# A change to a kernel

A Trainium2 kernel in raw Bass. Each change is traced through the code before it is run; then its result is given, and at the end why.

## The inputs

From the reference program:

~~~python
kernel_name = 'mk_lm_tower_d1_tok_ids1024_r4_347945'
~~~

The reference program's inputs, by name, type and shape:

~~~text
x: int32 [64, 256]
L0_tok_embed_table: float32 [32768, 256]
L0_attn_Wf: float32 [256, 256]
L0_attn_Wi: float32 [256, 256]
L0_attn_Wh: float32 [256, 256]
L0_ffn_fast_b: float32 [16, 16]
L0_ffn_w_fc: float32 [1024, 256]
L0_ffn_w_proj: float32 [256, 1024]
L0_ffn_u: float32 [1024, 16]
L0_ffn_v: float32 [16, 256]
L0_ffn_gate: float32 []
~~~

## The kernel

This version passes the check below. Parts that the changes do not touch are left out, as marked.

~~~python
from contextlib import ExitStack
import concourse.bass as bass
from concourse import mybir
ALU = mybir.AluOpType
ACT = mybir.ActivationFunctionType
AX = mybir.AxisListType.X
F32 = mybir.dt.float32
F16 = mybir.dt.float16
BF16 = mybir.dt.bfloat16
I32 = mybir.dt.int32
P = 128
SEQS, T = 64, 256
D = 256
V = 32768
HID = 1024
R = 16
CHUNK = 512
N = SEQS * T // CHUNK
TILES = CHUNK // P
KD = D // P
FC = HID // P
EPS = 1e-5
FMAX = 3.4028234663852886e38
# ... lines 24 to 27 left out
FIRST_LOOP, LAST_LOOP = 3, N - 4
def build(nc, ids, table, wf, wi, wh, fast_b, w_fc, w_proj, u, v, gate, out):
    ctx = ExitStack()
    with ctx:
        def sb(name, shape, dt=F32):
            return ctx.enter_context(nc.sbuf_tensor(name, shape, dt))
        def sem(name):
            return ctx.enter_context(nc.semaphore(name))
        ident = sb("ident", [P, P])
        w_hi = sb("w_hi", [P, KD, 6, P], F16)
        w_lo = sb("w_lo", [P, KD, 6, P], F16)
        w_back = sb("w_back", [P, 6])
        fc_t = sb("fc_t", [P, KD, HID], BF16)
        low_a = sb("low_a", [P, KD, P], F16)
        low_u = sb("low_u", [P, HID], F16)
        relu_scale = sb("relu_scale", [P, FC])
        proj_t = sb("proj_t", [P, FC, D], BF16)
        proj_scale = sb("proj_scale", [P, D])
        minus_half = sb("minus_half", [P, TILES])
# ... lines 47 to 54 stand in the diff
        moments = [sb(f"moments{k}", [P, TILES, 2]) for k in range(2)]
# ... lines 56 to 63 stand in the diff
        cand_lin = sb("cand_lin", [P, KD, CHUNK])
        cand = sb("cand", [P, KD, CHUNK])
        value = sb("value", [P, KD, CHUNK])
        hid = sb("hid", [P, KD, CHUNK])
        low = sb("low", [P, CHUNK], F16)
        relu = sb("relu", [P, 2, 2, CHUNK])
        sq = sb("sq", [P, 2, 2, CHUNK])
        sq_hi = sb("sq_hi", [P, FC, CHUNK], F16)
        sq_lo = sb("sq_lo", [P, FC, CHUNK], F16)
        y_sb = sb("y_sb", [P, TILES, D])
        out_sb = sb("out_sb", [P, 2, TILES, D])
        ids_sb = sb("ids_sb", [P, P], I32)
        ids_f = sb("ids_f", [P, 4, P])
        w_raw = sb("w_raw", [P, 6, D])
# ... lines 78 to 80 left out
        fc_raw = sb("fc_raw", [P, FC, D])
        fc_a = sb("fc_a", [P, FC, D])
        fc_b = sb("fc_b", [P, FC, D], BF16)
# ... lines 84 to 93 left out
        u_hi = sb("u_hi", [P, FC, R], F16)
# ... lines 95 to 107 left out
        v_sb = sb("v_sb", [R, D])
        fb_sb = sb("fb_sb", [R, R])
        fb_t = sb("fb_t", [R, R])
        a_sb = sb("a_sb", [R, D])
        a_sq = sb("a_sq", [R, D])
        a_ss = sb("a_ss", [R, 1])
        a_norm = sb("a_norm", [R, 1])
        a_pow = sb("a_pow", [R, 1], I32)
        a_inv = sb("a_inv", [R, 1])
        a_nb = sb("a_nb", [R, P])
        plus_half = sb("plus_half", [R, 1])
        ones = sb("ones", [P, P])
        a_hi = sb("a_hi", [P, KD, R], F16)
        turned = ctx.enter_context(nc.psum_tensor("turned", [P, 1024], F32))
        y_ps = ctx.enter_context(nc.psum_tensor("y_ps", [P, TILES, D], F32))
# ... lines 123 to 129 stand in the diff
        ids_in, w_in, fc_in, pj_in, low_in = (sem(x) for x in ("ids_in", "w_in", "fc_in", "pj_in", "low_in"))
        blank_ready, ident_ready, consts_ready = sem("blank_ready"), sem("ident_ready"), sem("consts_ready")
        dve_chain = sem("dve_chain")
        ids_turned, idx_ready, ids_masked = sem("ids_turned"), sem("idx_ready"), sem("ids_masked")
        w_scaled, w_turned, w_hi_ready, w_lo_ready = (sem(x) for x in ("w_scaled", "w_turned", "w_hi_ready", "w_lo_ready"))
        fb_turned, fb_ready, a_ready, a_copied, a_summed, a_rooted, a_scaled, a_turned, low_a_ready = (sem(x) for x in (
            "fb_turned", "fb_ready", "a_ready", "a_copied", "a_summed", "a_rooted", "a_scaled", "a_turned", "low_a_ready"))
        anorm_spread, bound_set, bound_spread, u_ready, u_turned, u_copied = (sem(x) for x in (
            "anorm_spread", "bound_set", "bound_spread", "u_ready", "u_turned", "u_copied"))
        abs_summed, u_scaled, diag_ready, scales_set = (sem(x) for x in (
# ... lines 140 to 159 stand in the diff
        value_ready = sem("value_ready")
        scanned = sem("scanned")
        hid_turned = sem("hid_turned")
        h1_ready = sem("h1_ready")
        low_done = sem("low_done")
        low_hi_ready = sem("low_hi_ready")
        low_ready = sem("low_ready")
        fc_done = sem("fc_done")
        relu_ready = sem("relu_ready")
        sq_ready = sem("sq_ready")
        sq_hi_ready = sem("sq_hi_ready")
        sq_lo_ready = sem("sq_lo_ready")
# ... lines 172 to 175 left out
        def wait(eng, s, count):
            if not isinstance(count, int) or count > 0:
                eng.wait_ge(s, count)
        def pass_on(eng, passed, n):
            if not isinstance(n, int):
                eng.sem_inc(passed, 1)
        def steps(eng, step):
            for n in range(FIRST_LOOP):
                step(n, n // 2, n % 2)
            with eng.Fori(0, (LAST_LOOP + 1 - FIRST_LOOP) // 2) as i:
                step(i * 2 + FIRST_LOOP, i + FIRST_LOOP // 2, FIRST_LOOP % 2)
                step(i * 2 + FIRST_LOOP + 1, i + (FIRST_LOOP + 1) // 2, (FIRST_LOOP + 1) % 2)
            for n in range(LAST_LOOP + 1, N + 1):
# ... lines 189 to 194 stand in the diff
            sp.dma_start(ids_sb[:, :], ids.rearrange("b (h p) -> (b h) p", p=P)).then_inc(ids_in, 16)
            for g, w in enumerate((wf, wi, wh)):
                sp.dma_start(w_raw[:, 2 * g:2 * g + 2, :], w.rearrange("(h p) d -> p h d", p=P)).then_inc(w_in, 16)
            sp.dma_start(v_sb[:, :], v[:, :]).then_inc(low_in, 16)
            sp.dma_start(fb_sb[:, :], fast_b[:, :]).then_inc(low_in, 16)
            sp.dma_start(gate_sb[:, :], gate.partition_broadcast(P)).then_inc(low_in, 16)
# ... lines 201 to 207 stand in the diff
                first = sp.snap(m * CHUNK) if not isinstance(m, int) else m * CHUNK
                sp.wait_ge(out_ready, m + 1)
                sp.dma_start(out[bass.ds(first, CHUNK), :].rearrange("(j p) d -> p j d", p=P),
                             out_sb[:, even, :, :]).then_inc(stored[even], 16)
            steps(sp, step)
            for s in stored:
                sp.wait_ge(s, 16 * (N // 2))
        @block.gpsimd
        def _(pool):
            pool.memset(ident[:, :], 0.0).then_inc(blank_ready, 1)
            pool.memset(minus_half[:, :], -0.5).then_inc(consts_ready, 1)
            pool.memset(plus_half[:, :], 0.5).then_inc(consts_ready, 1)
            pool.memset(ones[:, :], 1.0).then_inc(consts_ready, 1)
            pool.wait_ge(blank_ready, 1)
# ... lines 222 to 228 stand in the diff
                pool.tensor_copy(idx_now[:, par, :], idx_all[:, bass.ds(c * TILES, TILES)]).then_inc(idx_set, 1)
                pool.wait_ge(raw_cleared, c + 1)
                pool.wait_ge(idx_set, c + 1)
                pass_on(pool, pool_passed, c)
                for j in range(TILES):
                    pool.indirect_dma_start(
                        rows_raw[:, par, j, :], None, table,
                        bass.IndirectOffsetOnAxis(ap=idx_now[:, par, j:j + 1], axis=0),
                        bounds_check=V - 1, oob_is_err=False).then_inc(gathered[par], 16)
            def root(k, c):
                pool.wait_ge(moments_ready[k], TILES * (c + 1))
                pass_on(pool, pool_passed, c)
                pool.tensor_scalar(var_eps[k][:, :], moments[k][:, :, 1], EPS, None, ALU.add)\
# ... lines 242 to 254 left out
            def step(n, h, par):
                m = n - 1
                first = isinstance(n, int) and n == 1
                if known_below(n, N - 1) and not first:
                    root(0, n + 1)
                if isinstance(n, int) and n == 0:
# ... lines 261 to 264 left out
                if known_below(n, N):
                    for e in range(KD):
                        pool.wait_ge(cand_ready, 2 * n + e + 1)
                        wait(pool, scanned, 4 * (n - 1) + 2 * e + 2)
# ... lines 269 to 271 left out
                if isinstance(n, int) and n == 0:
                    root(1, n)
                    pool.wait_ge(u_scaled, 1)
                    pool.tensor_tensor(u_diag[:, :, :], ident[:, :].unsqueeze(1).to_broadcast([P, FC, P]),
                                       u_inv[:, :].unsqueeze(2).to_broadcast([P, FC, P]), ALU.mult)\
                        .then_inc(diag_ready, 1)
                if first:
                    root(0, n + 1)
                if known_below(n, N - 3) and not (isinstance(n, int) and n == 0):
                    clear(n + 3, 1 - par)
                    gather(n + 3, 1 - par)
                if not isinstance(n, int) or 0 < n < N:
                    root(1, n)
                if not isinstance(n, int) or n > 0:
                    wait(pool, stored[1 - par], (h if par else h - 1) * 16)
                    pool.wait_ge(h1_ready, m + 1)
                    pool.wait_ge(y_scaled, m + 1)
                    pool.tensor_tensor(out_sb[:, 1 - par, :, :], y_sb[:, :, :], h1[:, 1 - par, :, :], ALU.add)\
                        .then_inc(out_ready, 1)
            steps(pool, step)
        @block.scalar
        def _(act):
            act.wait_ge(fc_in, 16)
            for g in range(FC):
                act.activation(fc_a[:, g, :], fc_raw[:, g, :], ACT.Abs, accum_out=fc_s[:, 0, g:g + 1])\
                    .then_inc(abs_summed, 1)
            for b in range(3):
                act.wait_ge(w_turned, b + 1)
                act.activation(w_hi[:, :, :, :].rearrange("p k g e -> p (k g e)")[:, b * 512:(b + 1) * 512],
                               bank[b][:, :], ACT.Copy).then_inc(w_hi_ready, 1)
            act.wait_ge(pj_in, 16)
            for k in range(KD):
# ... lines 304 to 311 stand in the diff
                wait(act, fc_done, FC * m)
                act.activation(low[:, :], bank[0][:, :], ACT.Copy).then_inc(low_hi_ready, 1)
            def copy_fc(b):
                k, g = divmod(4 * b, FC)
                act.wait_ge(fc_turned, b + 1)
                act.activation(fc_t[:, k, g * P:(g + 4) * P], fc_area[b], ACT.Copy).then_inc(fc_copied, 1)
            def copy_proj(b):
                act.wait_ge(pj_turned, b + 1)
                act.activation(proj_t[:, 2 * b:2 * b + 2, :], y_ps[:, 2 * (b % 2):2 * (b % 2) + 2, :], ACT.Copy)\
                    .then_inc(pj_copied, 1)
            def step(n, h, par):
# ... lines 323 to 333 stand in the diff
                                (forget, ACT.Sigmoid, 0.0), (inp, ACT.Sigmoid, 0.0),
                                (cand_sig, ACT.Sigmoid, 0.0), (cand_lin, ACT.Identity, 0.5))):
                            g = min(q, 2)
                            act.wait_ge(gate_done, 6 * n + 3 * e + g + 1)
                            if q == 0:
                                wait(act, scanned, 4 * (n - 1) + 2 * e + 2)
                            if q == 1:
                                wait(act, value_ready, 2 * (n - 1) + e + 1)
                            if q >= 2:
# ... lines 343 to 350 stand in the diff
                            if isinstance(n, int) and (n, e, q) == (0, 0, 1):
                                act.wait_ge(a_ready, 1)
# ... lines 353 to 359 stand in the diff
                                    copy_fc(b)
                elif back:
                    low_high(m)
                if isinstance(n, int) and n == 1:
                    for b in range(2, 4):
                        copy_fc(b)
                    for b in range(2):
                        act.wait_ge(u_turned, b + 1)
                        act.activation(low_u[:, b * 512:(b + 1) * 512], y_half[b], ACT.Copy)\
                            .then_inc(u_copied, 1)
                for p in range(FC // 2):
                    if back:
                        for f in (2 * p, 2 * p + 1):
                            act.wait_ge(fc_done, FC * m + f + 1)
                            wait(act, sq_ready, 4 * m + p - 1)
                            act.activation(relu[:, p % 2, f % 2, :], bank[fc_bank[f]][:, :], ACT.Relu,
                                           scale=relu_scale[:, f:f + 1]).then_inc(relu_ready, 1)
                        act.wait_ge(relu_ready, FC * m + 2 * p + 2)
# ... lines 378 to 389 stand in the diff
            pe.wait_ge(ident_ready, 1)
            pe.wait_ge(ids_masked, 1)
            pe.transpose(y_ps[:, 0, 0:P], ids_f[:, 3, :], ident[:, :]).then_inc(ids_turned, 1)
            pe.wait_ge(w_scaled, 1)
            for b in range(3):
                for q in range(4):
                    k, g = divmod(4 * b + q, 6)
                    ins = pe.transpose(bank[b][:, q * P:(q + 1) * P], w_raw[:, g, k * P:(k + 1) * P], ident[:, :])
                ins.then_inc(w_turned, 1)
            def low_rank_product(p):
                if p == 0:
                    pe.wait_ge(low_in, 64)
                    pe.transpose(y_ps[0:R, 2, 32:32 + R], fb_sb[:, :], ident[0:R, 0:R]).then_inc(fb_turned, 1)
                if p == 1:
                    pe.wait_ge(fb_ready, 1)
                    pe.matmul(y_ps[0:R, 1, :], fb_t[:, :], v_sb[:, :], start=True, stop=True).then_inc(a_ready, 1)
                if p == 5:
                    pe.wait_ge(a_scaled, 2)
                    for k in range(KD):
                        pe.transpose(y_ps[:, 2, 64 + k * R:64 + (k + 1) * R], a_sb[:, k * P:(k + 1) * P],
# ... lines 410 to 423 stand in the diff
            def spread_proj_scale():
                pe.wait_ge(scales_set, KD)
                for k in range(KD):
                    ins = pe.matmul(y_ps[:, 3, k * P:(k + 1) * P], pj_b[:, k, :], ident[:, :], start=True, stop=True)
                ins.then_inc(pj_spread, 1)
            def turn_fc(b):
                if b >= 2:
                    pe.wait_ge(fc_copied, b - 1)
                for q in range(4):
                    k, g = divmod(4 * b + q, FC)
                    ins = pe.matmul(fc_area[b][:, q * P:(q + 1) * P], fc_b[:, g, k * P:(k + 1) * P], u_diag[:, g, :],
                                    start=True, stop=True)
                ins.then_inc(fc_turned, 1)
            def turn_u():
                for b in range(2):
                    pe.wait_ge(u_ready, b + 1)
                    for q in range(4):
                        ins = pe.transpose(y_half[b][:, q * P:(q + 1) * P],
                                           u_parts[:, 4 * b + q, :, :, :, :].rearrange("p a b c r -> p (a b c r)"),
                                           ident[:, :])
                    ins.then_inc(u_turned, 1)
            def turn_proj(b):
                pe.wait_ge(pj_ready, KD)
                if b < 2:
                    pe.wait_ge(u_copied, 2)
                else:
                    pe.wait_ge(pj_copied, b - 1)
                for f in range(2):
                    for k in range(KD):
                        ins = pe.transpose(y_ps[:, 2 * (b % 2) + f, k * P:(k + 1) * P],
# ... lines 454 to 461 stand in the diff
                    pe.wait_ge(gate_taken, 8 * n + 1)
# ... lines 463 to 478 stand in the diff
                            wait(pe, relu_ready, FC * (n - 2) + (6, 7, 8, 5)[p])
                            if isinstance(n, int) and n == 1:
                                pe.wait_ge(gate_taken, 8)
                            if isinstance(n, int) and n == 0:
                                pe.wait_ge(w_lo_ready, 3)
                        else:
                            pe.wait_ge(gate_taken, 8 * n + (2, 4)[p - 4])
# ... lines 486 to 516 stand in the diff
                    for b in range(2, 4):
                        turn_fc(b)
                    turn_u()
                    pe.wait_ge(fc_copied, 4)
                    pe.wait_ge(u_copied, 2)
                    pe.wait_ge(u_ready, 2)
                for f in range(FC):
                    if back:
                        if f == 1:
                            pe.wait_ge(low_ready, m + 1)
                            pe.wait_ge(low_hi_ready, m + 1)
                        elif f > 3:
                            pe.wait_ge(relu_ready, FC * m + f - 3)
                        elif front:
                            pe.wait_ge(gate_taken, 8 * n + (5, 0, 6, 8)[f])
                        else:
# ... lines 533 to 562 stand in the diff
                        pe.wait_ge(pj_copied, 4)
                    for f in range(FC):
                        if f % 2 == 0:
                            pe.wait_ge(sq_hi_ready, 4 * m + f // 2 + 1)
                            pe.wait_ge(sq_lo_ready, 4 * m + f // 2 + 1)
                        for j in range(TILES):
                            for part in (sq_hi, sq_lo):
                                ins = pe.matmul(y_ps[:, j, :], part[:, f, j * P:(j + 1) * P], proj_t[:, f, :],
                                                start=(f == 0 and j % 2 == 0 and part is sq_hi),
                                                stop=(f == FC - 1 and part is sq_lo), skip_group_check=True)
                    ins.then_inc(y_done, 1)
            steps(pe, step)
        @block.vector
        def _(dve):
            chain = [0]
            def mark(ins):
                chain[0] += 1
                return ins.then_inc(dve_chain, 1)
# ... lines 581 to 587 left out
            mark(dve.tensor_tensor(ids_f[:, 0, :], ids_f[:, 0, :], ids_f[:, 1, :], ALU.add))
# ... lines 589 to 593 left out
            mark(dve.scalar_tensor_tensor(ids_f[:, 1, :], ids_f[:, 0, :], -float(V), ids_f[:, 2, :], ALU.add, ALU.mult))
            settle()
            dve.tensor_scalar(ids_f[:, 3, :], ids_f[:, 1, :], float(V), None, ALU.add).then_inc(ids_masked, 1)
# ... lines 597 to 600 left out
            settle()
            mark(dve.tensor_scalar(w_max[:, :], w_max[:, :], 2.0 ** -60, None, ALU.max))
            settle()
            mark(dve.tensor_scalar(w_pow[:, :], w_max[:, :].bitcast(I32), EXPONENT, None, ALU.bitwise_and))
            settle()
            mark(dve.tensor_scalar(w_back[:, :], w_pow[:, :].bitcast(F32), 1 / W_TOP, None, ALU.mult))
            settle()
            mark(dve.reciprocal(w_inv[:, :], w_back[:, :]))
            settle()
            for g in range(6):
                ins = mark(dve.tensor_scalar(w_raw[:, g, :], w_raw[:, g, :], w_inv[:, g:g + 1], None, ALU.mult))
            settle()
            dve.tensor_copy(w_max[:, 0:1], w_inv[:, 0:1]).then_inc(w_scaled, 1)
# ... lines 614 to 626 stand in the diff
                dve.wait_ge(stats_ready[k], TILES * (c + 1))
                pass_on(dve, dve_passed, c)
                for j in range(TILES):
# ... lines 630 to 642 stand in the diff
                mark(dve.tensor_scalar(a_norm[:, :], a_norm[:, :], 2.0 ** -60, None, ALU.max))
                settle()
                mark(dve.tensor_scalar(a_pow[:, :], a_norm[:, :].bitcast(I32), EXPONENT, None, ALU.bitwise_and))
                settle()
                mark(dve.reciprocal(a_inv[:, :], a_pow[:, :].bitcast(F32)))
                settle()
                dve.wait_ge(consts_ready, 3)
                dve.wait_ge(a_copied, 1)
                dve.tensor_scalar(a_sb[:, :], a_sb[:, :], a_inv[:, :], LOW_TOP, ALU.mult, ALU.mult).then_inc(a_scaled, 1)
                dve.tensor_scalar(a_nb[:, :], ones[0:R, :], a_pow[:, :].bitcast(F32), None, ALU.mult).then_inc(a_scaled, 1)
            def split_low_rank():
                dve.wait_ge(a_turned, KD)
                a_cols = y_ps[:, 2, 64:64 + KD * R].rearrange("p (k r) -> p k r", k=KD)
                mark(dve.tensor_copy(a_hi[:, :, :], a_cols))
                settle()
                low_av = low_a[:, :, :].rearrange("p k (s a u r) -> p k s a u r", s=2, a=2, u=2)
                for s in range(2):
                    for q in range(2):
                        mark(dve.tensor_copy(low_av[:, :, s, 0, q, :], a_hi[:, :, :]))
                        mark(dve.tensor_tensor(low_av[:, :, s, 1, q, :], a_cols, a_hi[:, :, :], ALU.subtract))
                settle()
                dve.tensor_copy(a_nb[:, 0:1], a_inv[:, :]).then_inc(low_a_ready, 1)
            def over_rank(column):
                return column.unsqueeze(2).to_broadcast([P, FC, R])
            def halve_scales(scales, summed, width):
                dve.wait_ge(abs_summed, summed)
                mark(dve.tensor_scalar(scales[:, 0, :], scales[:, 0, :], 1 / width, 1e-5, ALU.mult, ALU.max))
# ... lines 670 to 676 left out
            def make_ternary(weights, below, scales, ternary, parts, ready):
                settle()
                for g in range(parts):
                    dve.scalar_tensor_tensor(ternary[:, g, :], weights[:, g, :], scales[:, 1, g:g + 1],
                                             below[:, g, :], ALU.is_gt, ALU.subtract).then_inc(ready, 1)
            def scale_u():
                dve.wait_ge(anorm_spread, 1)
# ... lines 684 to 689 left out
                mark(dve.tensor_reduce(u_sum[:, :], u_0[:, :, :], AX, ALU.add, apply_absolute_value=True))
# ... lines 691 to 695 left out
                mark(dve.scalar_tensor_tensor(bound[:, :], fc_s[:, 0, :], 256.0, bound[:, :], ALU.mult, ALU.add))
# ... lines 697 to 709 left out
            def split_u():
# ... lines 711 to 716 left out
                for q in range(4):
                    mark(dve.tensor_copy(u_parts[:, :, q // 2, q % 2, 0, :], u_hi[:, :, :]))
                    mark(dve.tensor_tensor(u_parts[:, :, q // 2, q % 2, 1, :], u_1[:, :, :], u_hi[:, :, :], ALU.subtract))
                settle()
                dve.tensor_copy(bound_2[:, :], bound_1[:, :]).then_inc(u_ready, 1)
            def set_output_scales():
# ... lines 723 to 725 left out
                mark(dve.tensor_reduce(bound_2[:, :], y_ps[:, 2, P:D], AX, ALU.max))
# ... lines 727 to 738 left out
            halve_scales(fc_s, FC, D)
            mark_below(fc_raw, fc_a, fc_s, range(2))
            guard(0, 64, 0)
            guard_sum(0, 0)
            dve.wait_ge(h0_ready, 1)
            measure(0, 0, h0[:, 0, :, :])
            for b in range(3):
                dve.wait_ge(w_hi_ready, b + 1)
                whole = [w[:, :, :, :].rearrange("p k g e -> p (k g e)")[:, b * 512:(b + 1) * 512] for w in (w_hi, w_lo)]
                dve.tensor_tensor(whole[1], bank[b][:, :], whole[0], ALU.subtract).then_inc(w_lo_ready, 1)
            normalise(0, 0, h0[:, 0, :, :])
            guard(1, 64, 1)
            guard_sum(1, 1)
            x_low(0, 0)
            def step(n, h, par):
# ... lines 754 to 762 stand in the diff
                    measure(0, n + 1, h0[:, 1 - par, :, :])
                if known_below(n, N - 1) and not first:
                    measure_next()
                if isinstance(n, int) and n == 0:
# ... lines 767 to 774 stand in the diff
                    dve.tensor_tensor(cand[:, e, :], cand_lin[:, e, :], cand_sig[:, e, :], ALU.max)\
                        .then_inc(cand_ready, 1)
                def scan(e):
                    dve.wait_ge(value_ready, 2 * n + e + 1)
                    wait(dve, hid_turned, n)
                    for s in range(CHUNK // T):
                        at = slice(s * T, (s + 1) * T)
                        dve.tensor_tensor_scan(hid[:, e, at], forget[:, e, at], value[:, e, at], 0.5,
                                               ALU.mult, ALU.add).then_inc(scanned, 1)
                if front:
                    candidate(0)
                if isinstance(n, int) and n == 0:
                    scale_low_rank()
                elif first:
                    split_u()
                elif known_below(n, N - 1) and not first:
# ... lines 791 to 796 stand in the diff
                        .then_inc(low_ready, 1)
                if known_below(n, N - 2):
                    guard(n + 2, 64 * (h + 2), par)
                if first:
                    set_output_scales()
                if front:
                    candidate(1)
                if isinstance(n, int) and n == 0:
                    x_low(0, 1)
                if first:
                    mark_below(pj_raw, pj_a, pj_s, range(KD))
                if front:
                    scan(1)
                if isinstance(n, int) and n == 0:
                    split_low_rank()
                if first:
                    make_ternary(pj_raw, pj_a, pj_s, pj_raw, KD, pj_ready)
                    measure_next()
                    normalise(0, n + 1, h0[:, 1 - par, :, :])
                for p in range(FC // 2):
                    if back:
                        dve.wait_ge(sq_ready, 4 * m + p + 1)
                        wait(dve, y_done, m)
                        dve.tensor_copy(sq_hi[:, 2 * p:2 * p + 2, :], sq[:, p % 2, :, :]).then_inc(sq_hi_ready, 1)
# ... lines 821 to 828 stand in the diff
                    wait(dve, out_ready, n - 1)
                    dve.tensor_tensor(h1[:, par, :, :], turned_rows, h0[:, par, :, :], ALU.add).then_inc(h1_ready, 1)
                    dve.wait_ge(h1_ready, n + 1)
                    measure(1, n, h1[:, par, :, :])
                if known_below(n, N - 2):
# ... lines 834 to 839 stand in the diff
                    spread_scales()
                if back:
                    dve.wait_ge(y_done, m + 1)
                    wait(dve, out_ready, m)
                    dve.wait_ge(u_ready, 2)
                    dve.tensor_tensor(y_sb[:, :, :], y_ps[:, :, :],
                                      proj_scale[:, :].unsqueeze(1).to_broadcast([P, TILES, D]), ALU.mult)\
                        .then_inc(y_scaled, 1)
            steps(dve, step)
def kernel(x, L0_tok_embed_table, L0_attn_Wf, L0_attn_Wi, L0_attn_Wh, L0_ffn_fast_b, L0_ffn_w_fc, L0_ffn_w_proj,
           L0_ffn_u, L0_ffn_v, L0_ffn_gate):
    import numpy as np
# ... lines 852 to 862 left out
    out = nc.dram_tensor("out", (SEQS * T, D), F32, kind="ExternalOutput").ap()
    build(nc, *aps, out)
    result = run_bass_kernel_spmd(nc, [arrays], core_ids=[0])
    return result.results[0]["out"].reshape(SEQS, T, D)
~~~

## The check

Each version is built for the chip and then run in the instruction-level simulator with its race detector on. The run must end, and the outputs must be finite and agree with the reference within bounds. A version can fail by a data race, a semaphore race, a deadlock, NaN or inf, wrong values, a read of memory that it has not written, or a refusal by the build. The simulator fills memory that was never written with NaN and refuses most reads of bytes that still belong to an earlier tile. The race detector takes semaphore waits and drains, with what follows from them, as order. Queue order serves between TensorE's matmuls and transposes, except in the row-tile case below; on another engine it does not order a compute instruction's write after an earlier compute instruction's read, whatever the distance. It also counts as data races, when nothing orders them, two engines on one PSUM bank and 32-partition quadrant, reads included; two matmuls from different row tiles of one tiling mode into one bank and quadrant; and two Pool instructions in which different Q7 cores both read or both write the same 16 partitions, the cores being counted from each operand's start partition. A wait on an engine's compute instruction covers its earlier compute instructions. Most reads of SBUF or PSUM bytes last written under another tensor's name are refused, padding included.

## Change 1, to the kernel above

~~~diff
--- before.py
+++ after.py
@@ -47,8 +47,7 @@
         idx_all = sb("idx_all", [P, N * TILES], I32)
         idx_now = sb("idx_now", [P, 2, TILES], I32)
         rows_raw = sb("rows_raw", [P, 2, TILES, D])
-        rows_pos = sb("rows_pos", [P, TILES, D])
-        rows_neg = sb("rows_neg", [P, TILES, D])
+        rows_fin = sb("rows_fin", [P, TILES, D])
         h0 = sb("h0", [P, 2, TILES, D])
         h1 = sb("h1", [P, 2, TILES, D])
         stats = [sb(f"stats{k}", [P, TILES, 6]) for k in range(2)]
@@ -56,8 +55,8 @@
         var_eps = [sb(f"var_eps{k}", [P, TILES]) for k in range(2)]
         rstd = [sb(f"rstd{k}", [P, TILES]) for k in range(2)]
         normed = [sb(f"normed{k}", [P, TILES, D]) for k in range(2)]
-        x_hi = [sb(f"x_hi{k}", [P, KD, CHUNK], F16) for k in range(2)]
-        x_lo = [sb(f"x_lo{k}", [P, KD, CHUNK], F16) for k in range(2)]
+        x_rows = [sb(f"x_rows{k}", [P, 2, TILES, D], F16) for k in range(2)]
+        x_cols = [sb(f"x_cols{k}", [P, 2 - k, 2, TILES, KD, P], F16) for k in range(2)]
         forget = sb("forget", [P, KD, CHUNK])
         inp = sb("inp", [P, KD, CHUNK])
         cand_sig = sb("cand_sig", [P, KD, CHUNK])
@@ -123,7 +122,6 @@
         bank = [ctx.enter_context(nc.psum_tensor(f"bank{k}", [P, CHUNK], F32)) for k in range(4)]
         gate_bank = (0, 1, 2, 3, 1, 2)
         fc_bank = (3, 0, 1, 2, 3, 0, 1, 2)
-        turned_cols = turned[:, :].rearrange("p (k t) -> p k t", k=KD)
         y_half = [y_ps[:, 2 * b:2 * b + 2, :].rearrange("p j d -> p (j d)") for b in range(2)]
         fc_area = [turned[:, 512 * (b % 2):512 * (b % 2 + 1)] for b in range(4)]
         turned_rows = turned[:, :].rearrange("p (j d) -> p j d", j=TILES)
@@ -140,20 +138,20 @@
             "abs_summed", "u_scaled", "diag_ready", "scales_set"))
         fc_ready, fc_turned, fc_copied, pj_ready, pj_turned, pj_copied, pj_spread = (sem(x) for x in (
             "fc_ready", "fc_turned", "fc_copied", "pj_ready", "pj_turned", "pj_copied", "pj_spread"))
-        pool_passed, dve_passed = sem("pool_passed"), sem("dve_passed")
+        pool_passed, dve_passed, sp_passed = sem("pool_passed"), sem("dve_passed"), sem("sp_passed")
         raw_cleared = sem("raw_cleared")
         idx_set = sem("idx_set")
         gathered = [sem("gathered_even"), sem("gathered_odd")]
-        raw_split = sem("raw_split")
+        raw_bounded = sem("raw_bounded")
         h0_ready = sem("h0_ready")
         stats_ready = [sem("stats_ready0"), sem("stats_ready1")]
         moments_ready = [sem("moments_ready0"), sem("moments_ready1")]
         var_ready = [sem("var_ready0"), sem("var_ready1")]
         rstd_ready = [sem("rstd_ready0"), sem("rstd_ready1")]
         normed_ready = [sem("normed_ready0"), sem("normed_ready1")]
-        x_turned = [sem("x_turned0"), sem("x_turned1")]
         x_hi_ready = [sem("x_hi_ready0"), sem("x_hi_ready1")]
         x_lo_ready = [sem("x_lo_ready0"), sem("x_lo_ready1")]
+        x_landed = [sem("x_landed0"), sem("x_landed1")]
         gate_done = sem("gate_done")
         gate_taken = sem("gate_taken")
         cand_ready = sem("cand_ready")
@@ -189,6 +187,8 @@
                 step(n, n // 2, n % 2)
         def known_below(n, limit):
             return not isinstance(n, int) or n < limit
+        def x_part(k, par, part):
+            return x_cols[k][:, par, part, :, :, :]
         block = ctx.enter_context(nc.Block())
         @block.sync
         def _(sp):
@@ -201,7 +201,21 @@
             sp.dma_start(u_raw[:, :, :], u.rearrange("(g p) r -> p g r", p=P)).then_inc(low_in, 16)
             sp.dma_start(fc_raw[:, :, :], w_fc.rearrange("(g p) d -> p g d", p=P)).then_inc(fc_in, 16)
             sp.dma_start(pj_raw[:, :, :], w_proj.rearrange("(g p) f -> p g f", p=P)).then_inc(pj_in, 16)
+            def turn_rows(k, c, par):
+                for part, ready in enumerate((x_hi_ready[k], x_lo_ready[k])):
+                    sp.wait_ge(ready, c + 1)
+                    pass_on(sp, sp_passed, c)
+                    sp.dma_start_transpose(x_part(k, par, part).rearrange("p j k t -> p (j k) t"),
+                                           x_rows[k][:, part, :, :].rearrange("p j d -> p (j d)"))\
+                        .then_inc(x_landed[k], 16)
+            turn_rows(0, 0, 0)
             def step(n, h, par):
+                if known_below(n, N - 1):
+                    wait(sp, gate_done, 6 * n)
+                    turn_rows(0, n + 1, 1 - par)
+                if known_below(n, N):
+                    wait(sp, fc_done, FC * n)
+                    turn_rows(1, n, 0)
                 if isinstance(n, int) and n == 0:
                     return
                 m, even = n - 1, 1 - par
@@ -222,7 +236,7 @@
             pool.affine_select(out=ident[:, :], in_=ident[:, :], compare_op=ALU.not_equal, fill=1.0, base=0,
                                pattern=[[-1, P]], channel_multiplier=1).then_inc(ident_ready, 1)
             def clear(c, par):
-                wait(pool, raw_split, 2 * (c - 1))
+                wait(pool, h0_ready, c - 1)
                 pass_on(pool, pool_passed, c)
                 pool.memset(rows_raw[:, par, :, :], 0.0).then_inc(raw_cleared, 1)
             def gather(c, par):
@@ -304,8 +318,9 @@
                 act.activation(pj_a[:, k, :], pj_raw[:, k, :], ACT.Abs, accum_out=pj_s[:, 0, k:k + 1])\
                     .then_inc(abs_summed, 1)
             def x_high(k, c):
-                act.wait_ge(x_turned[k], c + 1)
-                act.activation(x_hi[k][:, :, :], turned_cols, ACT.Copy).then_inc(x_hi_ready[k], 1)
+                act.wait_ge(normed_ready[k], TILES * (c + 1))
+                wait(act, x_landed[k], 32 * c)
+                act.activation(x_rows[k][:, 0, :, :], normed[k][:, :, :], ACT.Copy).then_inc(x_hi_ready[k], 1)
             x_high(0, 0)
             def low_high(m):
                 act.wait_ge(low_done, m + 1)
@@ -323,11 +338,6 @@
                 m = n - 1
                 front = known_below(n, N)
                 back = not isinstance(n, int) or n > 0
-                def columns():
-                    wait(act, fc_done, FC * m)
-                    x_high(1, m)
-                if back and not front:
-                    columns()
                 if front:
                     for e in range(KD):
                         for q, (dst, func, bias) in enumerate((
@@ -343,8 +353,6 @@
                                 wait(act, cand_ready, 2 * (n - 1) + e + 1)
                             act.activation(dst[:, e, :], bank[gate_bank[3 * e + g]][:, :], func, bias=bias,
                                            scale=w_back[:, 2 * g + e:2 * g + e + 1]).then_inc(gate_taken, 1)
-                            if back and (e, q) == (0, 1):
-                                columns()
                             if isinstance(n, int) and (n, e, q) == (0, 0, 0):
                                 act.wait_ge(fb_turned, 1)
                                 act.activation(fb_t[:, :], y_ps[0:R, 2, 32:32 + R], ACT.Copy).then_inc(fb_ready, 1)
@@ -353,7 +361,9 @@
                                 act.activation(a_sb[:, :], y_ps[0:R, 1, :], ACT.Copy).then_inc(a_copied, 1)
                                 act.activation(a_sq[:, :], y_ps[0:R, 1, :], ACT.Square, accum_out=a_ss[:, :])\
                                     .then_inc(a_summed, 1)
-                            if back and (e, q) == (1, 0):
+                            if (e, q) == (1, 0) and known_below(n, N - 1) and not (isinstance(n, int) and n == 1):
+                                x_high(0, n + 1)
+                            if back and (e, q) == (1, 1):
                                 low_high(m)
                             if isinstance(n, int) and (n, e, q) == (1, 1, 1):
                                 for b in range(2):
@@ -378,12 +388,13 @@
                         wait(act, sq_lo_ready, 4 * m + p - 1)
                         act.activation(sq[:, p % 2, :, :], relu[:, p % 2, :, :], ACT.Square)\
                             .then_inc(sq_ready, 1)
-                    if p == 1 and known_below(n, N - 1):
-                        act.wait_ge(gate_done, 6 * (n + 1))
-                        x_high(0, n + 1)
                     if isinstance(n, int) and n == 1:
+                        if p == 1:
+                            x_high(0, n + 1)
                         for b in ((0,), (1,), (2, 3), ())[p]:
                             copy_proj(b)
+                if front:
+                    x_high(1, n)
             steps(act, step)
         @block.tensor
         def _(pe):
@@ -410,14 +421,6 @@
                                      ident[0:R, 0:R]).then_inc(a_turned, 1)
                     pe.matmul(y_ps[:, 2, 0:R], a_nb[:, :], ident[0:R, 0:R], start=True, stop=True)\
                         .then_inc(anorm_spread, 1)
-            def turn(k, c):
-                pe.wait_ge(normed_ready[k], TILES * (c + 1))
-                for e in range(KD):
-                    for j in range(TILES):
-                        ins = pe.transpose(turned_cols[:, e, j * P:(j + 1) * P],
-                                           normed[k][:, j, e * P:(e + 1) * P], ident[:, :])
-                ins.then_inc(x_turned[k], 1)
-            turn(0, 0)
             def turn_bound():
                 pe.wait_ge(bound_set, 1)
                 pe.transpose(y_ps[:, 2, P:D], bound_b[:, :], ident[:, :]).then_inc(bound_spread, 1)
@@ -454,8 +457,7 @@
                                            pj_raw[:, k, (2 * b + f) * P:(2 * b + f + 1) * P], ident[:, :])
                 ins.then_inc(pj_turned, 1)
             def low_rank(n, m, front):
-                pe.wait_ge(x_hi_ready[1], m + 1)
-                pe.wait_ge(x_lo_ready[1], m + 1)
+                pe.wait_ge(x_landed[1], 32 * (m + 1))
                 if isinstance(n, int) and n == 1:
                     pe.wait_ge(low_a_ready, 1)
                 if front:
@@ -463,16 +465,16 @@
                 else:
                     pe.wait_ge(relu_ready, FC * (n - 2) + 6)
                 for k in range(KD):
-                    pe.matmul(bank[0][:, :], low_a[:, k, :], x_hi[1][:, k, :], start=(k == 0), stop=False)
-                    ins = pe.matmul(bank[0][:, :], low_a[:, k, :], x_lo[1][:, k, :], start=False, stop=(k == KD - 1))
+                    for part in range(2):
+                        ins = pe.matmul(bank[0][:, :], low_a[:, k, :], x_part(1, 0, part)[:, :, k, :],
+                                        start=(k == 0 and part == 0), stop=(k == KD - 1 and part == 1))
                 ins.then_inc(low_done, 1)
             def step(n, h, par):
                 m = n - 1
                 front = known_below(n, N)
                 back = not isinstance(n, int) or n > 0
                 if front:
-                    pe.wait_ge(x_hi_ready[0], n + 1)
-                    pe.wait_ge(x_lo_ready[0], n + 1)
+                    pe.wait_ge(x_landed[0], 32 * (n + 1))
                     for p in range(6):
                         e, g = divmod(p, 3)
                         if p < 4:
@@ -486,31 +488,24 @@
                         q = 2 * g + e
                         for k in range(KD):
                             for w in (w_hi, w_lo):
-                                for x in (x_hi, x_lo):
-                                    ins = pe.matmul(bank[gate_bank[p]][:, :], w[:, k, q, :], x[0][:, k, :],
-                                                    start=(k == 0 and w is w_hi and x is x_hi),
-                                                    stop=(k == KD - 1 and w is w_lo and x is x_lo))
+                                for part in range(2):
+                                    ins = pe.matmul(bank[gate_bank[p]][:, :], w[:, k, q, :],
+                                                    x_part(0, par, part)[:, :, k, :],
+                                                    start=(k == 0 and w is w_hi and part == 0),
+                                                    stop=(k == KD - 1 and w is w_lo and part == 1))
                         ins.then_inc(gate_done, 1)
-                        if back and p == 1:
-                            pe.wait_ge(h1_ready, n)
-                            turn(1, m)
-                        if back and p == 3:
+                        if back and p == 4:
                             low_rank(n, m, True)
                         if isinstance(n, int) and n == 0:
                             low_rank_product(p)
                         if isinstance(n, int) and (n, p) == (1, 4):
-                            pe.wait_ge(x_hi_ready[1], 1)
-                            pe.wait_ge(x_lo_ready[1], 1)
+                            pe.wait_ge(h1_ready, 1)
                             pe.wait_ge(fc_ready, FC)
                             pe.wait_ge(diag_ready, 1)
                             for b in range(2):
                                 turn_fc(b)
                 elif back:
-                    pe.wait_ge(h1_ready, n)
-                    turn(1, m)
                     low_rank(n, m, False)
-                if isinstance(n, int) and n == 0:
-                    turn(0, 1)
                 if isinstance(n, int) and n == 1:
                     turn_bound()
                     spread_proj_scale()
@@ -533,30 +528,23 @@
                             pe.wait_ge(relu_ready, FC * (n - 2) + (5, 0, 7, 8)[f])
                         dst = bank[fc_bank[f]]
                         for k in range(KD):
-                            pe.matmul(dst[:, :], fc_t[:, k, f * P:(f + 1) * P], x_hi[1][:, k, :],
-                                      start=(k == 0), stop=False)
-                            pe.matmul(dst[:, :], fc_t[:, k, f * P:(f + 1) * P], x_lo[1][:, k, :],
-                                      start=False, stop=False)
+                            for part in range(2):
+                                pe.matmul(dst[:, :], fc_t[:, k, f * P:(f + 1) * P], x_part(1, 0, part)[:, :, k, :],
+                                          start=(k == 0 and part == 0), stop=False)
                         if f == 0:
                             pe.wait_ge(low_ready, m + 1)
                         pe.matmul(dst[:, :], low_u[:, f * P:(f + 1) * P], low[:, :], start=False, stop=True)\
                             .then_inc(fc_done, 1)
-                    if f == 3 and known_below(n, N - 1) and not (isinstance(n, int) and n == 0):
-                        wait(pe, x_hi_ready[1], n)
-                        wait(pe, x_lo_ready[1], n)
-                        turn(0, n + 1)
                     if isinstance(n, int) and n == 1 and f in (1, 2, 4, 5):
                         turn_proj((1, 2, 4, 5).index(f))
-                if front:
-                    pe.wait_ge(scanned, 4 * (n + 1))
-                    ahead = min(n + 2, N) if isinstance(n, int) else n + 2
-                    pe.wait_ge(x_hi_ready[0], ahead)
-                    pe.wait_ge(x_lo_ready[0], ahead)
-                    for j in range(TILES):
-                        for e in range(KD):
-                            ins = pe.transpose(turned_rows[:, j, e * P:(e + 1) * P],
-                                               hid[:, e, j * P:(j + 1) * P], ident[:, :])
-                    ins.then_inc(hid_turned, 1)
+                    if front and f == 5:
+                        pe.wait_ge(scanned, 4 * (n + 1))
+                        wait(pe, h1_ready, n)
+                        for j in range(TILES):
+                            for e in range(KD):
+                                ins = pe.transpose(turned_rows[:, j, e * P:(e + 1) * P],
+                                                   hid[:, e, j * P:(j + 1) * P], ident[:, :])
+                        ins.then_inc(hid_turned, 1)
                 if back:
                     wait(pe, y_scaled, m)
                     if isinstance(n, int) and n == 1:
@@ -614,13 +602,12 @@
             def guard(c, wait_h, par):
                 dve.wait_ge(gathered[par], wait_h)
                 wait(dve, h0_ready, c)
-                dve.tensor_scalar(rows_pos[:, :, :], rows_raw[:, par, :, :], 0.0, FMAX, ALU.max, ALU.min)\
-                    .then_inc(raw_split, 1)
-                dve.tensor_scalar(rows_neg[:, :, :], rows_raw[:, par, :, :], 0.0, -FMAX, ALU.min, ALU.max)\
-                    .then_inc(raw_split, 1)
+                dve.tensor_scalar(rows_fin[:, :, :], rows_raw[:, par, :, :], -FMAX, FMAX, ALU.max, ALU.min)\
+                    .then_inc(raw_bounded, 1)
             def guard_sum(c, par):
-                dve.wait_ge(raw_split, 2 * (c + 1))
-                dve.tensor_tensor(h0[:, par, :, :], rows_pos[:, :, :], rows_neg[:, :, :], ALU.add).then_inc(h0_ready, 1)
+                dve.wait_ge(raw_bounded, c + 1)
+                dve.scalar_tensor_tensor(h0[:, par, :, :], rows_raw[:, par, :, :], 0.0, rows_fin[:, :, :],
+                                         ALU.min, ALU.max).then_inc(h0_ready, 1)
             def measure(k, c, rows):
                 for j in range(TILES):
                     dve.bn_stats(stats[k][:, j, :], rows[:, j, :]).then_inc(stats_ready[k], 1)
@@ -630,13 +617,14 @@
                     dve.bn_aggr(moments[k][:, j, :], stats[k][:, j, :]).then_inc(moments_ready[k], 1)
             def normalise(k, c, rows):
                 dve.wait_ge(rstd_ready[k], c + 1)
-                wait(dve, x_turned[k], c)
+                wait(dve, x_hi_ready[k], c)
+                wait(dve, x_lo_ready[k], c)
                 for j in range(TILES):
                     dve.tensor_scalar(normed[k][:, j, :], rows[:, j, :], moments[k][:, j, 0:1],
                                       rstd[k][:, j:j + 1], ALU.subtract, ALU.mult).then_inc(normed_ready[k], 1)
             def x_low(k, c):
                 dve.wait_ge(x_hi_ready[k], c + 1)
-                dve.tensor_tensor(x_lo[k][:, :, :], turned_cols, x_hi[k][:, :, :], ALU.subtract)\
+                dve.tensor_tensor(x_rows[k][:, 1, :, :], normed[k][:, :, :], x_rows[k][:, 0, :, :], ALU.subtract)\
                     .then_inc(x_lo_ready[k], 1)
             def scale_low_rank():
                 dve.wait_ge(a_rooted, 1)
@@ -754,9 +742,6 @@
                 m = n - 1
                 front = known_below(n, N)
                 back = not isinstance(n, int) or n > 0
-                def x_low_1(m):
-                    wait(dve, fc_done, FC * m)
-                    x_low(1, m)
                 first = isinstance(n, int) and n == 1
                 def measure_next():
                     dve.wait_ge(h0_ready, n + 2)
@@ -767,8 +752,6 @@
                     normalise(0, 1, h0[:, 1, :, :])
                     mark_below(fc_raw, fc_a, fc_s, range(2, FC))
                     make_ternary(fc_raw, fc_a, fc_s, fc_b, FC, fc_ready)
-                if back:
-                    x_low_1(m)
                 def candidate(e):
                     dve.wait_ge(gate_taken, 8 * n + 4 * e + 4)
                     wait(dve, value_ready, 2 * (n - 1) + e + 1)
@@ -791,6 +774,8 @@
                     normalise(0, n + 1, h0[:, 1 - par, :, :])
                 if front:
                     scan(0)
+                if known_below(n, N - 1) and not (isinstance(n, int) and n <= 1):
+                    x_low(0, n + 1)
                 if back:
                     dve.wait_ge(low_hi_ready, m + 1)
                     dve.tensor_tensor(low[64:P, :], bank[0][64:P, :], low[64:P, :], ALU.subtract)\
@@ -821,8 +806,7 @@
                         dve.wait_ge(sq_hi_ready, 4 * m + p + 1)
                         dve.tensor_tensor(sq_lo[:, 2 * p:2 * p + 2, :], sq[:, p % 2, :, :],
                                           sq_hi[:, 2 * p:2 * p + 2, :], ALU.subtract).then_inc(sq_lo_ready, 1)
-                    if p == 1 and known_below(n, N - 1) and not (isinstance(n, int) and n == 0):
-                        dve.wait_ge(gate_done, 6 * (n + 1))
+                    if p == 1 and first:
                         x_low(0, n + 1)
                 if front:
                     dve.wait_ge(hid_turned, n + 1)
@@ -834,6 +818,8 @@
                     guard_sum(n + 2, par)
                 if front:
                     normalise(1, n, h1[:, par, :, :])
+                if front:
+                    x_low(1, n)
                 if isinstance(n, int) and n == 0:
                     halve_scales(pj_s, FC + KD, HID)
                     scale_u()
~~~

### Trace

1. Hunks in order.
- `rows_pos`/`rows_neg` become `rows_fin`.
- `x_hi`/`x_lo` become `x_rows[k]` [P,2,TILES,D] F16 and `x_cols[k]` [P,2-k,2,TILES,KD,P] F16.
- `turned_cols` removed.
- Semaphores: `sp_passed`, `raw_bounded`, `x_landed` added; `raw_split`, `x_turned` removed.
- `x_part` helper.
- SP: `turn_rows` DMA transposes, waiting on `x_hi_ready`/`x_lo_ready`, `gate_done`, `fc_done`.
- Pool `clear` waits `h0_ready` c-1.
- ACT `x_high` copies `normed` to `x_rows`; `columns` removed; `x_high(0)`, `low_high`, `x_high(1)` moved.
- PE: `turn` removed; matmuls read `x_part`, wait `x_landed`; `low_rank` at p==4; the `hid` transpose moves to f==5.
- DVE: `guard`, `guard_sum`, `normalise`, `x_low` rewritten; `x_low` calls moved.

Constants: N=32, TILES=4, KD=2, FC=8.

2. DMA transpose legality. The Trainium skill, "DMA: Bandwidth & Descriptors", requires an HWDGE queue, a 2-byte dtype, an SBUF destination and one transposing stream at a time. All are issued from SP, F16, into SBUF. Source [128,1024], destination [128,8,128]: block (j,k) holds row tile j, features k*128.., so `[:, :, k, :]` gives 4×128=512 tokens in order. How the builder treats the 3-D destination the Trainium skill does not say.

3. Space. Removed per partition: 2×4 KiB + 4×2 KiB = 16 KiB. Added: 4 + 2×4 + 8 + 4 = 24 KiB. Growth 8 KiB; the total cannot be formed, allocations being left out.

4. `x_landed[k]`: each `turn_rows` issues two DMAs, +16 each. Could a wait of 32(c+1) be met by mixed increments? All waits are multiples of 32. The DMAs of chunk c+1 wait `x_hi_ready[k] >= c+2`, which comes from `x_high(k,c+1)` behind `wait(act, x_landed[k], 32 * c)` with c+1, meaning both DMAs of chunk c landed. So 32(c+1) is reached only by chunks 0..c. But PE's own wait `x_landed[0] >= 32(n+1)` against the increments of chunk n+1: SP step n waits `gate_done >= 6n` and, in `turn_rows`, `x_hi_ready[0] >= n+2`, which ACT raises in `x_high(0,n+1)` behind a wait on a gate of PE step n, so PE step n has passed its wait when chunk n+1 increments arrive. The value has passed through 32(n+1) with exactly chunks 0..n counted first, so what the wait implies is unchanged.

5. `x_rows` reuse. Hi half: ACT write of chunk c follows `x_landed >= 32c` (DMA reads done). DVE's read of the hi half in `x_low(k,c-1)` precedes the lo DMA of c-1, which counts in that 32c. Lo half: `x_low(k,c)` waits `x_hi_ready >= c+1`, inheriting the same wait. Both ordered.

6. `x_cols` reuse. k=0: chunk n+1 goes into slot 1-par, last read by gates of step n-1; `wait(sp, gate_done, 6 * n)` covers them. k=1: chunk n overwrites the single slot, read in PE step n (m=n-1) by `low_rank` and the fc matmuls; those end at `fc_done = FC*(m+1) = 8n`, matching `wait(sp, fc_done, FC * n)`. n=31: 248, correct.

7. `normed` reuse: `normalise(k,c)` waits `x_hi_ready >= c` and `x_lo_ready >= c`, the two readers of chunk c-1. Settled by those lines.

8. `guard`/`guard_sum`. `rows_fin` rewrite follows `h0_ready >= c`. `clear(c)` overwrites the slot of chunk c-2, read by `guard_sum(c-2)`, which makes `h0_ready` c-1; the wait matches. Value: max(min(raw,0), raw) = raw for finite rows. Is the write to `h0[:, par]` for chunk n+2 ordered after the read of chunk n in the `h1` add? `dve.wait_ge(h1_ready, n + 1)` precedes it.

9. `turned`. The `hid` transpose at step n follows the `h1` add of n-1 through `wait(pe, h1_ready, n)`. At n=1, `turn_fc(0,1)` waits `h1_ready >= 1`, and `pe.wait_ge(fc_copied, 4)` precedes the f loop, so the f==5 transpose follows all four copies.

10. Bank 0 with `low_rank` at p==4. It waits `gate_taken >= 8n+1` (gate 0 read). `low_high(m)` at (1,1) reads it; DVE reads `bank[0][64:P]` after `low_hi_ready`; fc f==1 waits both. Gate p=5 writes bank 2 after `gate_taken 8n+4`. No conflict on the bank.

11. Progress, step 0. DVE preamble: `normalise(0,0)`, `x_low(0,0)`; SP turns chunk 0; PE gates run. ACT at (1,0) runs `x_high(0,1)`, needing `normed_ready[0] >= 8`, from `normalise(0, 1, ...)` early in DVE step 0, before the candidates. DVE `x_low(0,1)` follows `candidate(1)`; `scan(1)` follows. PE f==5 waits `scanned >= 4`, gives `hid_turned` 1. DVE does `h1`, `measure(1,0)`, Pool `root(1,0)`, `normalise(1,0)`, ACT `x_high(1,0)`, DVE `x_low(1,0)`, SP `turn_rows(1,0)`. No cycle.

12. Step 1. SP waits `gate_done >= 6`, then blocks on `x_hi_ready[0] >= 3`. PE p==4 `low_rank` needs `x_landed[1] >= 32`, issued in SP step 0: available. `x_high(0,2)` sits at ACT p==1, needing `fc_done >= 4` and `normed_ready[0] >= 12` from the `first` block before DVE's p loop; `x_low(0,2)` at DVE p==1 needs only that. PE f==5 waits `scanned >= 8`, earlier in DVE. `turn_proj` waits `pj_ready`, made before the p loop. Completes.

13. Middle step n=10. PE: gates, p==4 `low_rank` needs `x_landed[1] >= 320`, `turn_rows(1,9)` in SP step 9, after `fc_done >= 72` and `x_low(1,9)` ending DVE step 9's front part. ACT (1,0): `x_high(0,11)` needs `normalise(0,11)`, after `candidate(0)`, which needs `gate_taken 84`; Pool `root(0,11)` opens its step. DVE: `scan(0)`, `x_low(0,11)`, then `low_hi_ready >= 10` from ACT (1,1), needing `low_done` and gate p=4. PE f==0 waits `low_ready`; f==3 waits `gate_taken 88`. PE f==5 waits `scanned >= 44`; `scan(1)` needs the gates, Pool's value and `hid_turned >= 10` from PE step 9. DVE's p loop needs `sq_ready` up to 40, hence `fc_done 80`, which PE gives after f==5. ACT `x_high(1,10)` waits on `normalise(1,10)`, needing Pool `root(1,10)`, which precedes Pool's `y_scaled` wait. No cycle.

14. Last steps. n=31: no k=0 turn; `x_high(1,31)`, `turn_rows(1,31)`. n=32: `low_rank` waits `x_landed[1] >= 1024` = 32×32, reached; `low_high(31)` runs under `elif back`.

15. Removed waits. ACT's `fc_done` wait in `columns` and `gate_done` at p==1 guarded `x_hi`, now guarded on SP. PE's `h1_ready`/`normed_ready[1]` waits before `low_rank` are implied by `x_landed[1]`. At n=1 `turn_bound` and `turn_u` write `y_ps` after DVE's step-0 reads: `scale_u` now comes after `x_low(1,0)`, so `x_landed[1]` does not cover it, as `x_lo_ready[1]` from step 1 formerly did. `turn_fc` waits `diag_ready`, after `u_scaled`, and `turn_bound` waits `bound_set`; the lines raising `u_scaled` and `bound_set` in `scale_u` are left out. `halve_scales(pj_s...)` feeds `scales_set`. DVE's PSUM read in `scale_u` (after `anorm_spread`) feeds `bound`, which `bound_set` guards.

16. Weighing. No certain fault appears in the printed lines. Open risks: a build refusal of the SBUF-to-SBUF transpose or the 8 KiB growth, and the step-0 `y_ps` ordering in unseen lines. The riskiest new access is the transpose overwriting the single `x_cols[1]` slot, closed by `wait(sp, fc_done, FC * n)`. The forecast is a pass.

Verdict before the run: it passes the check (chance of passing: 62 in 100).

### Result

The version failed with a data race.

~~~text
PsumBankConflict: PSUM bank conflict (core 0): DVE READ(y_ps) and the earlier PE WRITE(y_ps) both use PSUM bank 3, partitions 0-31, and nothing orders them: the earlier instruction is PE instruction #66 and engine DVE is only synchronized with PE instructions through #65.
Prior Instruction I-1384 :  PE Matmult out=[dt.float32@y_ps_set+512:[[1024, 128], [1, 16]]] in=[dt.float32@ident_set:[[128, 16], [1, 16]], dt.float32@a_nb_set:[[128, 16], [1, 128]]] start_tensor_calc=True stop_tensor_calc=True tile_size=(32, 128) tile_position=(0, 0)  update:S[anorm_spread]++1
Current Instruction I-3188 : DVE TensorCopy wait:S[a_turned]>=2 out=[dt.float16@a_hi_set:[[32, 128], [1, 32]]] in=[dt.float32@y_ps_set+576:[[1024, 128], [1, 32]]]  update:S[dve_chain]++1
~~~

## Trying a fix

PE instruction #66 is the `a_nb` matmul that raises `anorm_spread`. Before it come 1 ids transpose, 12 weight transposes, 48 gate matmuls, `fb_turned`, `a_ready` and the two `a_turned` transposes, #64 and #65. `split_low_rank` waits only `a_turned`, so #66 may write bank 3 while DVE reads `a_cols`. Formerly `x_low(0, 1)`, earlier in DVE's step, waited for `x_high`, which waited `x_turned` from `turn(0, 1)`, behind #66. The change removed `turn` and made `x_high` wait `normed_ready`, raised by DVE itself, so that cover vanished. The repair must put #66 before the first read. A wait on `anorm_spread` in `split_low_rank` also orders its last line, which writes `a_nb[:, 0:1]`, after #66's read. `scale_u` already waits `anorm_spread`.

~~~diff
--- before.py
+++ after.py
@@ -641,4 +641,5 @@
             def split_low_rank():
                 dve.wait_ge(a_turned, KD)
+                dve.wait_ge(anorm_spread, 1)
                 a_cols = y_ps[:, 2, 64:64 + KD * R].rearrange("p (k r) -> p k r", k=KD)
                 mark(dve.tensor_copy(a_hi[:, :, :], a_cols))
~~~

The wait covers #66 and the PE instructions before it, and PE's next write to `y_ps` is `turn_bound` behind `bound_set`. PE issues #66 straight after the transposes already awaited, so no cycle arises; `anorm_spread` is raised once, and no space is added. What remains is a second fault past this point: an ordering lost in left-out lines of steps 0 and 1, or in the loop. The printed waits there appear complete, so a pass is likely. Chance of passing: 77 in 100.

The patched version passed the check.

The pass confirms that the wait on `anorm_spread` clears the reported conflict and that no second failure follows in this check; it was not run on a chip. The patch cures the fault, giving up only a DVE read beside #66, and makes the `a_turned` wait redundant. That it also protects `a_nb[:, 0:1]` was not tested alone. It is not the only mend that the printed code allows: with the `a_nb` matmul issued before the two transposes, the `a_turned` wait would cover it too. That order was not run. The rule asks only that the two accesses be ordered, so "The repair must put #66 before the first read" is too strong.

## Why change 1 failed

The rule that decides the case stands in the check and in the Trainium skill, "PSUM — Partial Sum Buffer": two engines on one bank and quadrant must be ordered, even at disjoint columns. The wait on `x_landed` that `x_high` gained does not restore the order lost with `x_turned[0]`: for `x_high(0, 1)` it counts only chunk 0's two DMA transposes, which do not wait for #66.

On a chip, that page gives `PSUM_COLLISION` and wrong reads if the two accesses overlap. Whether the timing makes them overlap is not run.

The trace in hindsight. No step visited `split_low_rank`. Step 15, "Removed waits", listed the waits on ACT and before `low_rank`, but not the removed `turn(0, 1)` with its `x_turned[0]` increment. It did not ask what else that increment ordered.

Step 11 passed the spot with "DVE `x_low(0,1)` follows `candidate(1)`; `scan(1)` follows", testing progress only.

Both accesses and their waits were printed. Step 16's "No certain fault appears in the printed lines" is therefore false.

Its open risks missed the fault too: the build refusing the transpose or the growth, and "the step-0 `y_ps` ordering in unseen lines", which in step 15 meant the step-1 writes against `scale_u`. The fault is a step-0 `y_ps` ordering, but in printed lines. The patched version keeps all that code and passed. The counts in steps 3, 6, 13 and 14 hold on recount.

To carry over. When a change removes instructions that increment a semaphore, or waits on one, find what they ordered for other engines by way of chained waits, one-time setup code included. For each PSUM access downstream, check that the remaining waits order it before or after every access of another engine to that bank and quadrant, not only the write to the columns read.
